# A change to a kernel

A Trainium2 kernel in raw Bass. Each change is traced through the code before it is run; then its result is given, and at the end why.

## The inputs

From the reference program:

~~~python
kernel_name = 'mk_hybrid_d1_jaxref_r8_f080b5'
_drawn_inputs = setup_inputs
def setup_inputs(seed: int=0):
    np.random.seed(seed)
    _w = jnp.asarray
    def _L0_attn_a_setup():
        import jax, jax.numpy as jnp
        import numpy as np
        EMB, KDIM, B, S = (128, 64, 8, 256)
        key = jax.random.key(seed)
        kx, kq, kk, kv1, kv2 = jax.random.split(key, 5)
        def xavier(k, shape):
            fan_in, fan_out = shape
            lim = (6.0 / (fan_in + fan_out)) ** 0.5
            return jax.random.uniform(k, shape, jnp.float32, -lim, lim)
        return {'x': jax.random.normal(kx, (B, S, EMB), jnp.float32), 'w_q': xavier(kq, (EMB, KDIM)), 'w_k': xavier(kk, (EMB, KDIM)), 'w_v1': xavier(kv1, (EMB, KDIM)), 'w_v2': xavier(kv2, (KDIM, EMB))}
    _L0_attn_a_in = _L0_attn_a_setup()
    def _L0_attn_b_setup():
        import math
        import jax, jax.numpy as jnp
        import numpy as np
        B, C, D = (4, 256, 128)
        DQ = DV = 64
        H = 16
        key = jax.random.key(seed)
        kx, kq, kk, kv, kw = jax.random.split(key, 5)
        x = jax.random.normal(kx, (B, C, D), dtype=jnp.float32)
        Q = jax.random.normal(kq, (DQ, D, H), dtype=jnp.float32) / math.sqrt(D)
        K = jax.random.normal(kk, (DQ, D, H), dtype=jnp.float32) / math.sqrt(D)
        V = jax.random.normal(kv, (DV, D, H), dtype=jnp.float32) / math.sqrt(D)
        W = jax.random.normal(kw, (D, DV, H), dtype=jnp.float32) / math.sqrt(DV)
        return {'x': x, 'Q': Q, 'K': K, 'V': V, 'W': W}
    _L0_attn_b_in = _L0_attn_b_setup()
    def _L0_ffn_setup():
        import jax, jax.numpy as jnp
        import numpy as np
        TOP_K = 2
        key = jax.random.key(seed)
        ks = jax.random.split(key, 5)
        B, S, D, H, E = (2, 256, 128, 352, 8)
        x = jax.random.normal(ks[0], (B, S, D), dtype=jnp.float32)
        Wg = jax.random.normal(ks[1], (E, D), dtype=jnp.float32) * 0.02
        W1 = jax.random.normal(ks[2], (E, H, D), dtype=jnp.float32) * 0.02
        W2 = jax.random.normal(ks[3], (E, H, D), dtype=jnp.float32) * 0.02
        W3 = jax.random.normal(ks[4], (E, D, H), dtype=jnp.float32) * 0.02
        return {'x': x, 'Wg': Wg, 'W1': W1, 'W2': W2, 'W3': W3}
    _L0_ffn_in = _L0_ffn_setup()
    _d = {'L0_attn_a_x': _L0_attn_a_in['x'], 'L0_attn_a_w_q': _L0_attn_a_in['w_q'], 'L0_attn_a_w_k': _L0_attn_a_in['w_k'], 'L0_attn_a_w_v1': _L0_attn_a_in['w_v1'], 'L0_attn_a_w_v2': _L0_attn_a_in['w_v2'], 'L0_attn_b_Q': _L0_attn_b_in['Q'], 'L0_attn_b_K': _L0_attn_b_in['K'], 'L0_attn_b_V': _L0_attn_b_in['V'], 'L0_attn_b_W': _L0_attn_b_in['W'], 'L0_ffn_Wg': _L0_ffn_in['Wg'], 'L0_ffn_W1': _L0_ffn_in['W1'], 'L0_ffn_W2': _L0_ffn_in['W2'], 'L0_ffn_W3': _L0_ffn_in['W3']}
    _x0 = _d['L0_attn_a_x']
    _d['L0_attn_a_x'] = jax.random.normal(jax.random.fold_in(jax.random.key(seed), 1), (8, 512, 128), dtype=_x0.dtype)
    del _x0
    return _d
def setup_inputs(seed=0):
    import zlib
    import numpy as np
    out = dict(_drawn_inputs(seed))
    spreads = {}
    factors = {'L0_attn_b_Q': 8.0,
     'L0_attn_b_K': 8.0,
     'L0_ffn_Wg': 7.452,
     'L0_ffn_W1': 6.702,
     'L0_ffn_W2': 6.659,
     'L0_ffn_W3': 6.679}
    for name, (base, spread) in spreads.items():
        noise = np.random.default_rng([zlib.crc32(name.encode()), seed]).standard_normal(out[name].shape)
        drawn = base * np.exp(spread * noise) if base else spread * noise
        out[name] = jnp.asarray(drawn.astype(out[name].dtype))
    for name, factor in factors.items():
        out[name] = (out[name] * factor).astype(out[name].dtype)
    return out
~~~

## The kernel

This version passes the check below. Parts that the changes do not touch are left out, as marked.

~~~python
import concourse.bass as bass
from concourse import mybir
from contextlib import ExitStack
F32 = mybir.dt.float32
F32R = mybir.dt.float32r
BF16 = mybir.dt.bfloat16
ALU = mybir.AluOpType
ACT = mybir.ActivationFunctionType
AX = mybir.AxisListType
P = 128
NB, T, D = 8, 512, 128
QT = T // P
KD = 64
NH = 16
NP = NH // 2
NE, EH = 8, 352
NC = 3
EC = NE * NC
LAST = EH - 2 * P
EHP = 2848
EPS = 1e-5
MASKED = -3.0e38
P_AT = [0, 128, 384, 768]
# ... lines 24 to 29 stand in the diff
    if not isinstance(value, int) or value > 0:
        eng.wait_ge(sem, value)
def wait_apart(nc, dve, g, sem, value):
    wait(dve, sem, value)
    if not isinstance(value, int):
        nc.vector.memset(g.unused[:], 0.0)
def tokens(b):
    return bass.ds(b * T, T)
def tile(b, t):
    return b * QT + t
def three_passes(nc, out, st, mv, start, stop):
    nc.tensor.matmul(out, st[0], mv[0], start=start, stop=False)
    nc.tensor.matmul(out, st[0], mv[1], start=False, stop=False)
    return nc.tensor.matmul(out, st[1], mv[0], start=False, stop=stop)
# ... lines 44 to 51 left out
class Norm:
    def __init__(self, nc, ctx, name, xn=None):
        sb = lambda n, s, d: ctx.enter_context(nc.sbuf_tensor(f"{name}_{n}", s, d))
        sem = lambda n: ctx.enter_context(nc.semaphore(f"{name}_{n}"))
        self.stats = sb("stats", [P, QT, 6], F32)
        self.mv = sb("mv", [P, QT, 2], F32)
        self.veps = sb("veps", [P, QT], F32)
        self.rstd = sb("rstd", [P, QT], F32)
        self.xn = sb("xn", [P, T], F32) if xn is None else xn
# ... lines 61 to 64 left out
        self.xn_done = sem("xn_done")
        self.xnt_full = sem("xnt_full")
        self.hi_done = sem("hi_done")
        self.lo_done = sem("lo_done")
def norm_stats(nc, dve, g, n, b):
    for t in range(QT):
        nc.vector.bn_stats(n.stats[:, t, :], g.x_tok[:, tile(b, t), :]).then_inc(n.stats_done, 1)
    wait(dve, n.rstd_done, b)
    wait_apart(nc, dve, g, n.stats_done, b * QT + QT)
    for t in range(QT):
        nc.vector.bn_aggr(n.mv[:, t, :], n.stats[:, t, :]).then_inc(n.mv_done, 1)
def norm_rstd(nc, pool, g, n, b):
    wait(pool, n.xn_done, b * QT)
    pool.wait_ge(n.mv_done, b * QT + QT)
# ... lines 79 to 88 stand in the diff
def norm_transpose(nc, pe, g, n, b, bank):
    pe.wait_ge(n.xn_done, b * QT + QT)
    for t in range(QT):
        last = nc.tensor.transpose(bank[:, t * P:t * P + P], n.xn[:, t * D:t * D + D], g.ident[:])
    last.then_inc(n.xnt_full, 1)
def norm_hi(nc, act, g, n, b, bank):
    act.wait_ge(n.xnt_full, b + 1)
    nc.scalar.activation(g.xn_hi[:, tokens(b)], bank[:], ACT.Copy).then_inc(n.hi_done, 1)
def norm_lo(nc, dve, g, n, b, bank):
    dve.wait_ge(n.hi_done, b + 1)
    nc.vector.tensor_tensor(g.xn_lo[:, tokens(b)], bank[:], g.xn_hi[:, tokens(b)].bitcast(F32),
                            ALU.subtract).then_inc(n.lo_done, 1)
def prepare(nc, g, ins):
    x, w_q, w_k, w_v1, w_v2, Q, K, V, W, Wg, W1, W2, W3 = ins
    with ExitStack() as ctx:
        sb = lambda n, s, d: ctx.enter_context(nc.sbuf_tensor(n, s, d))
        pb = lambda n: ctx.enter_context(nc.psum_tensor(n, [P, 512], F32))
# ... lines 106 to 115 left out
        bank = [pb(f"prep_bank{i}") for i in range(4)]
        x_in = [sem(f"x_in{b}") for b in range(NB)]
# ... lines 118 to 135 left out
        for i, (parts, scale) in enumerate(((g.b_q, 1.0 / 128), (g.b_k, 1.0), (g.b_v, 1.0))):
            raw = qkv_raw[i][:].rearrange("p q h -> p h q")
            hi, lo = (part[:].rearrange("p (h q) -> p h q", h=NH) for part in parts)
# ... lines 139 to 146 left out
        for c in range(0, EC, 4):
            at = [(c + k) // NC * EH + (c + k) % NC * P for k in range(4)]
# ... lines 149 to 201 left out
        def _(dve):
            dve.wait_ge(consts, 13)
            for i in range(4):
                raw, scale, hi, lo, loaded, count = direct[i]
# ... lines 206 to 220 left out
            for i in range(4, len(direct)):
                raw, scale, hi, lo, loaded, count = direct[i]
# ... lines 223 to 230 left out
        def _(act):
            act.wait_ge(consts, 13)
            for i in range(4):
                raw, scale, hi, lo, loaded, count = direct[i]
                act.wait_ge(loaded, count)
                nc.scalar.activation(hi, raw, ACT.Copy, scale=scale).then_inc(direct_hi, 1)
            with act.Fori(0, NB) as b:
                norm_hi(nc, act, g, n, b, norm_bank[0])
            for i in range(4, len(direct)):
                raw, scale, hi, lo, loaded, count = direct[i]
                act.wait_ge(loaded, count)
                nc.scalar.activation(hi, raw, ACT.Copy, scale=scale).then_inc(direct_hi, 1)
            for i, (tiles, loaded, count, hi, lo) in enumerate(groups):
                act.wait_ge(turned, i + 1)
                nc.scalar.activation(hi, bank[i % 4][:, 0:len(tiles) * tiles[0][2]], ACT.Copy).then_inc(turned_hi, 1)
        @block.tensor
        def _(pe):
# ... lines 248 to 252 left out
            for i, (tiles, loaded, count, hi, lo) in enumerate(groups):
                pe.wait_ge(loaded, count)
                wait(pe, turned_lo, i - 3)
                for k, (src, ident, width) in enumerate(tiles):
                    last = nc.tensor.transpose(bank[i % 4][:, k * width:k * width + width], src, ident)
                last.then_inc(turned, 1)
class Head:
    def __init__(self, nc, ctx, name, g, probs, v_cols):
        sb = lambda n, s, d: ctx.enter_context(nc.sbuf_tensor(f"{name}_{n}", s, d))
        pb = lambda n: ctx.enter_context(nc.psum_tensor(f"{name}_{n}", [P, 512], F32))
        sem = lambda n: ctx.enter_context(nc.semaphore(f"{name}_{n}"))
        self.ident, self.ident_bf, self.mask = g.ident, g.ident_bf, g.mask
        self.probs = [sb(f"probs{i}", [P, NPT], F32) for i in range(probs)]
        self.pt = (sb("pt_hi", [P, NPT], F32R), sb("pt_lo", [P, NPT], F32R))
        self.neg_max = sb("neg_max", [P, QT], F32)
        self.sums = sb("sums", [P, QT], F32)
        self.recip = sb("recip", [P, QT], F32)
        self.v = sb("v", [P, v_cols], F32R)
        self.y = sb("y", [P, T], F32)
# ... lines 272 to 282 stand in the diff
        self.s_full = sem("s_full")
        self.max_done = sem("max_done")
        self.exp_done = sem("exp_done")
        self.recip_done = sem("recip_done")
        self.probs_done = sem("probs_done")
        self.pv_full = sem("pv_full")
        self.low_done = sem("low_done")
        self.y_done = sem("y_done")
        self.y_hi_done = sem("y_hi_done")
        self.y_lo_done = sem("y_lo_done")
        self.z_full = sem("z_full")
        self.z_done = sem("z_done")
        self.zt_full = sem("zt_full")
        self.x_done = sem("x_done")
        self.x_cur_in = sem("x_cur_in")
def split_hi(nc, act, hd, r, n, dst, src=lambda bank: bank[:]):
    act.wait_ge(hd.filled, r + 1)
    nc.scalar.activation(dst, src(hd.ring[n % 3]), ACT.Copy).then_inc(hd.ring_hi, 1)
# ... lines 301 to 310 stand in the diff
                last = nc.tensor.transpose(hd.ring[(n + k) % 3][:, to:to + P],
                                           probs[:, P_AT[i] + j * P:P_AT[i] + j * P + P], hd.ident[:])
        last.then_inc(hd.filled, 1)
def head_transposed_hi(nc, act, hd, r, n):
    for k, (_, at, width) in enumerate(PT_BANKS):
        split_hi(nc, act, hd, r + k, n + k, hd.pt[0][:, at:at + width], lambda bank: bank[:, 0:width])
def head_transposed_lo(nc, dve, hd, r, n):
# ... lines 318 to 336 stand in the diff
    dve.wait_ge(hd.exp_done, u * QT + QT)
    wait(dve, hd.probs_done, u * QT)
    nc.vector.reciprocal(hd.recip[:], hd.sums[:]).then_inc(hd.recip_done, 1)
def head_probs(nc, pool, hd, u, probs):
    pool.wait_ge(hd.recip_done, u + 1)
    for i in range(QT):
        part = probs[:, P_AT[i]:P_AT[i] + (i + 1) * P]
        nc.gpsimd.tensor_tensor(part, part, hd.recip[:, i:i + 1].to_broadcast([P, (i + 1) * P]),
                                ALU.mult).then_inc(hd.probs_done, 1)
def head_pv(nc, pe, hd, u, r_end, v_at):
    pe.wait_ge(hd.ring_lo, r_end)
    wait(pe, hd.y_done, u)
    for j in range(QT):
        v = hd.v[:, v_at(j):v_at(j) + 2 * KD]
        for part in range(2):
            last = nc.tensor.matmul(hd.pv_bank[:, j * P:T], v, hd.pt[part][:, PT_AT[j]:PT_AT[j] + T - j * P],
                                    start=(j == 0 and part == 0), stop=(j == QT - 1 and part == 1))
    last.then_inc(hd.pv_full, 1)
def head_low(nc, act, hd, u, row, split):
    act.wait_ge(hd.pv_full, u + 1)
    wait(act, hd.y_lo_done, split)
    nc.scalar.activation(hd.y[row:row + KD, :], hd.pv_bank[KD:P, :], ACT.Copy).then_inc(hd.low_done, 1)
def head_y(nc, dve, hd, u, row):
    dve.wait_ge(hd.low_done, u + 1)
    y = hd.y[row:row + KD, :]
    nc.vector.tensor_tensor(y, hd.pv_bank[0:KD, :], y, ALU.add).then_inc(hd.y_done, 1)
def output_copy(nc, act, hd, b):
    act.wait_ge(hd.z_full, b + 1)
    nc.scalar.activation(hd.z[:], hd.z_bank[:], ACT.Copy).then_inc(hd.z_done, 1)
# ... lines 366 to 377 stand in the diff
    for part, src in zip(hd.x_cur, (g.xn_hi, g.xn_lo)):
        sp.dma_start(part[:].bitcast(F32), src[:, tokens(b)].bitcast(F32)).then_inc(hd.x_cur_in, 16)
def attention_a(nc, g):
    RA = 6
    with ExitStack() as ctx:
        hd = Head(nc, ctx, "a", g, 1, QT * 2 * KD)
        sb = lambda n, s, d: ctx.enter_context(nc.sbuf_tensor(n, s, d))
        n = Norm(nc, ctx, "n1", hd.z)
        q_stack = sb("q_stack", [P, T], F32R)
        k_twice = (sb("k_twice_hi", [P, T], F32R), sb("k_twice_lo", [P, T], F32R))
# ... lines 388 to 400 left out
        def _(sp):
            load_x_cur(sp, g, hd, 0)
            with sp.Fori(1, NB) as b:
                sp.wait_ge(hd.filled, t_at(b - 1) + 4)
                load_x_cur(sp, g, hd, b)
        @block.gpsimd
        def _(pool):
            def body(b):
                if live(b):
                    head_probs(nc, pool, hd, b, hd.probs[0])
                if live(b - 3):
                    norm_rstd(nc, pool, g, n, b - 3)
            steps(pool, body)
        @block.tensor
# ... lines 415 to 431 stand in the diff
                        last = three_passes(nc, hd.ring[2][:, t * KD:t * KD + KD],
                                            [x[:, t * P:t * P + P] for x in hd.x_cur],
                                            [g.a_wv1[0][:], g.a_wv1[1][:]], True, True)
                    last.then_inc(hd.filled, 1)
                if live(b):
                    for k, w in enumerate((g.a_wq, g.a_wk)):
                        wait(pe, hd.ring_lo, b * RA + k - 2)
                        three_passes(nc, hd.ring[k][:], [w[0][:], w[1][:]],
# ... lines 440 to 462 stand in the diff
                    head_transposed_hi(nc, act, hd, t_at(b - 1), 2)
                    split_hi(nc, act, hd, t_at(b - 1) + 3, 2, v_parts[0], v_bank)
                if live(b):
                    split_hi(nc, act, hd, b * RA, 0, q_stack[:])
                    split_hi(nc, act, hd, b * RA + 1, 1, k_twice[0][:])
                if live(b - 3):
                    output_copy(nc, act, hd, b - 3)
                if live(b - 2):
# ... lines 471 to 483 stand in the diff
                    head_transposed_lo(nc, dve, hd, t_at(b - 1), 2)
                    split_lo(nc, dve, hd, t_at(b - 1) + 3, 2, v_parts[1], v_parts[0], v_bank)
                if live(b):
                    dve.wait_ge(hd.ring_hi, b * RA + 1)
                    nc.vector.tensor_tensor(q_stack[KD:P, :], hd.ring[0][KD:P, :], q_stack[KD:P, :].bitcast(F32),
                                            ALU.subtract).then_inc(hd.ring_lo, 1)
                    split_lo(nc, dve, hd, b * RA + 1, 1, k_twice[1][:], k_twice[0][:])
                if live(b - 2):
                    dve.wait_ge(hd.y_hi_done, b - 1)
# ... lines 493 to 499 stand in the diff
                    norm_stats(nc, dve, g, n, b - 3)
                    norm_apply(nc, dve, g, n, b - 3)
            steps(dve, body)
def experts(nc, g, name, out=None):
    with ExitStack() as ctx:
        sb = lambda n, s, d: ctx.enter_context(nc.sbuf_tensor(f"{name}_{n}", s, d))
        pb = lambda n: ctx.enter_context(nc.psum_tensor(f"{name}_{n}", [P, 512], F32))
        sem = lambda n: ctx.enter_context(nc.semaphore(f"{name}_{n}"))
# ... lines 508 to 513 left out
        scores = sb("scores", [P, QT * NE], F32)
# ... lines 515 to 543 left out
        def _(pe):
            def turn(b, e):
# ... lines 546 to 551 left out
                for t in range(QT):
                    last = nc.tensor.transpose(turn_bank[:, t * P:t * P + P], y_sb[:, t * P:t * P + P], g.ident[:])
                last.then_inc(y_turned, 1)
            def body(b):
                for c in range(EC):
                    m = b * EC + c
                    e, k = divmod(c, NC)
                    if live(b):
                        mv = [x[:, tokens(b)] for x in (g.xn_hi, g.xn_lo)]
# ... lines 561 to 596 left out
            def body(b):
                for c in range(EC):
                    m = b * EC + c
                    if live(b):
                        act.wait_ge(gate_full, m + 1)
                        wait(act, hidden_done, m - 1)
                        nc.scalar.activation(act_gate[c % 2][:], gate_bank[c % 2][:], ACT.Silu).then_inc(silu_done, 1)
                        if c == 4:
                            act.wait_ge(sc_full, b + 1)
                            nc.scalar.activation(scores_t[:], turn_bank[:], ACT.Copy).then_inc(sc_copied, 1)
                    b1, c1 = lagging(b, c, 1)
                    if live(b1):
                        act.wait_ge(hidden_done, m)
                        wait(act, chunk_done, m - 3)
                        nc.scalar.activation(hidden_parts[c1 % 3][0][:], hidden[c1 % 2][:],
                                             ACT.Copy).then_inc(hi_done, 1)
                    b5, c5 = lagging(b, c, 5)
                    if c5 % NC == 0 and live(b5):
                        e5 = c5 // NC
                        act.wait_ge(chunk_done, b5 * EC + c5 + NC)
                        wait(act, y_turned, b5 * NE + e5)
                        nc.scalar.activation(y_sb[:], y_bank[e5 % 2][:], ACT.Copy).then_inc(y_copied, 1)
                    if out is None and c == 8 and live(b - 1):
                        norm_hi(nc, act, g, n, b - 1, turn_bank)
            each_sequence(act, body)
        @block.vector
        def _(dve):
# ... lines 624 to 655 left out
            def body(b):
                for c in range(EC):
                    m = b * EC + c
                    if live(b):
                        dve.wait_ge(up_full, m + 1)
                        dve.wait_ge(silu_done, m + 1)
                        wait(dve, lo_done, m - 1)
                        nc.vector.tensor_tensor(hidden[c % 2][:], act_gate[c % 2][:], up_bank[c % 2][:],
                                                ALU.mult).then_inc(hidden_done, 1)
                    b1, c1 = lagging(b, c, 1)
                    if live(b1):
                        dve.wait_ge(hi_done, m)
                        hi, lo = hidden_parts[c1 % 3]
# ... lines 669 to 691 left out
        def _(sp):
            if out is not None:
                with sp.Fori(0, NB) as b:
                    sp.wait_ge(added, b * NE + NE)
                    sp.dma_start(out[bass.ds(b * T, T), :].rearrange("(t p) d -> p t d", p=P),
                                 g.x_tok[:, bass.ds(b * QT, QT), :]).then_inc(stored, 16)
                sp.wait_ge(stored, NB * 16)
# ... lines 699 to 717 stand in the diff
        hd = Head(nc, ctx, "b", g, 2, 2 * VW)
        sb = lambda n, s, d: ctx.enter_context(nc.sbuf_tensor(n, s, d))
        n = Norm(nc, ctx, "n3", hd.z)
        q = (sb("q_hi", [P, T], F32R), sb("q_lo", [P, T], F32R))
# ... lines 722 to 890 stand in the diff
    with ExitStack() as ctx:
        sb = lambda n, s, d: ctx.enter_context(nc.sbuf_tensor(n, s, d))
        pair = lambda n, s: (sb(f"{n}_hi", s, F32R), sb(f"{n}_lo", s, F32R))
        g.x_tok = sb("x_tok", [P, NB * QT, D], F32)
        g.xn_hi, g.xn_lo = pair("xn", [P, NB * T])
        g.w1, g.w2 = pair("w1", [P, EHP]), pair("w2", [P, EHP])
        g.w3 = pair("w3", [P, EC * P])
        g.wg = pair("wg", [P, P])
        g.b_q, g.b_k, g.b_v = (pair(f"b_{c}", [P, NH * KD]) for c in "qkv")
        g.b_w = pair("b_w", [P, NP * P])
        g.ident = sb("ident", [P, P], F32)
        g.ident_bf = sb("ident_bf", [P, P], BF16)
        g.mask = sb("mask", [P, P], BF16)
        g.earlier = sb("earlier", [P, NE, NE], F32)
# ... lines 905 to 919 left out
def kernel(**inputs):
# ... lines 921 to 926 left out
    for name in _INS:
        a = _np.ascontiguousarray(inputs[name])
        arrays[f"in_{name}_dram"] = a
        args.append(nc.dram_tensor(f"in_{name}_dram", a.shape, _mybir.dt.from_np(a.dtype), kind="ExternalInput").ap())
# ... lines 931 to 934 left out
~~~

## The check

Each version is built for the chip and then run in the instruction-level simulator with its race detector on. The run must end, and the outputs must be finite and agree with the reference within bounds. A version can fail by a data race, a semaphore race, a deadlock, NaN or inf, wrong values, a read of memory that it has not written, or a refusal by the build. The simulator fills memory that was never written with NaN and refuses most reads of bytes that still belong to an earlier tile.

## Change 1, to the kernel above

~~~diff
--- before.py
+++ after.py
@@ -24,6 +24,8 @@
 PT_AT = {0: 0, 1: 512, 3: 896, 2: 1024}
 PT_BANKS = [((0,), 0, 512), ((1, 3), 512, 512), ((2,), 1024, 256)]
 NPT = 1280
+S_GROUPS = ((0, 1), (2,), (3,))
+S_AT = {0: (0, 0), 1: (0, P), 2: (1, 0), 3: (2, 0)}
 def live(b):
     return not isinstance(b, int) or 0 <= b < NB
 def wait(eng, sem, value):
@@ -79,10 +81,11 @@
     nc.gpsimd.tensor_tensor(n.veps[:], n.mv[:, :, 1], g.eps[:], ALU.add).then_inc(n.veps_done, 1)
     pool.wait_ge(n.veps_done, b + 1)
     nc.gpsimd.tensor_tensor(n.rstd[:], n.veps[:], g.minus_half[:], ALU.pow).then_inc(n.rstd_done, 1)
-def norm_apply(nc, dve, g, n, b):
+def norm_apply(nc, dve, g, n, b, xn_free=False):
     dve.wait_ge(n.rstd_done, b + 1)
     dve.wait_ge(n.mv_done, b * QT + QT)
-    wait(dve, n.xnt_full, b)
+    if not xn_free:
+        wait(dve, n.xnt_full, b)
     for t in range(QT):
         nc.vector.tensor_scalar(n.xn[:, t * D:t * D + D], g.x_tok[:, tile(b, t), :], n.mv[:, t, 0:1], n.rstd[:, t:t + 1],
                                 ALU.subtract, ALU.mult).then_inc(n.xn_done, 1)
@@ -272,11 +275,10 @@
         self.y_parts = (sb("y_hi", [P, T], F32R), sb("y_lo", [P, T], F32R))
         self.z = sb("z", [P, T], F32)
         self.x_cur = (sb("x_cur_hi", [P, T], F32R), sb("x_cur_lo", [P, T], F32R))
-        self.s_bank = [pb(f"s_bank{i}") for i in range(2)]
+        self.s_bank = [pb(f"s_bank{i}") for i in range(len(S_GROUPS))]
         self.ring = [pb(f"ring{i}") for i in range(3)]
         self.pv_bank = pb("pv_bank")
         self.z_bank = pb("z_bank")
-        self.aux_bank = pb("aux_bank")
         self.filled = sem("filled")
         self.ring_hi = sem("ring_hi")
         self.ring_lo = sem("ring_lo")
@@ -301,10 +303,10 @@
 def split_lo(nc, dve, hd, r, n, dst, hi, src=lambda bank: bank[:]):
     dve.wait_ge(hd.ring_hi, r + 1)
     nc.vector.tensor_tensor(dst, src(hd.ring[n % 3]), hi.bitcast(F32), ALU.subtract).then_inc(hd.ring_lo, 1)
-def head_transpose(nc, pe, hd, u, probs, r, n):
+def head_transpose(nc, pe, hd, u, probs, bank_free, n):
     pe.wait_ge(hd.probs_done, u * QT + QT)
     for k, (key_tiles, at, width) in enumerate(PT_BANKS):
-        wait(pe, hd.ring_lo, r + k - 2)
+        bank_free(k)
         for j in key_tiles:
             for i in range(j, QT):
                 to = PT_AT[j] - at + (i - j) * P
@@ -318,19 +320,24 @@
     for k, (_, at, width) in enumerate(PT_BANKS):
         split_lo(nc, dve, hd, r + k, n + k, hd.pt[1][:, at:at + width], hd.pt[0][:, at:at + width],
                  lambda bank: bank[:, 0:width])
+def s_tile(hd, i, at=0):
+    bank, col = S_AT[i]
+    return hd.s_bank[bank][:, col + at:col + (i + 1) * P]
+def s_free(pe, hd, u, group):
+    wait(pe, hd.exp_done, (u - 1) * QT + S_GROUPS[group][-1] + 1)
 def head_mask(nc, hd, i):
-    return nc.tensor.matmul(hd.s_bank[i % 2][:, i * P:i * P + P], hd.ident_bf[:], hd.mask[:],
-                            start=False, stop=True)
-def head_max(nc, dve, hd, u):
-    for i in range(QT):
-        dve.wait_ge(hd.s_full, u * QT + i + 1)
-        nc.vector.tensor_reduce(hd.neg_max[:, i:i + 1], hd.s_bank[i % 2][:, 0:(i + 1) * P], AX.X, ALU.max,
+    return nc.tensor.matmul(s_tile(hd, i, i * P), hd.ident_bf[:], hd.mask[:], start=False, stop=True)
+def head_max(nc, dve, hd, u, group):
+    dve.wait_ge(hd.s_full, u * len(S_GROUPS) + group + 1)
+    for i in S_GROUPS[group]:
+        nc.vector.tensor_reduce(hd.neg_max[:, i:i + 1], s_tile(hd, i), AX.X, ALU.max,
                                 negate=True).then_inc(hd.max_done, 1)
-def head_exp(nc, act, hd, u, probs):
-    wait(act, hd.recip_done, u)
-    for i in range(QT):
+def head_exp(nc, act, hd, u, group, probs):
+    if group == 0:
+        wait(act, hd.recip_done, u)
+    for i in S_GROUPS[group]:
         act.wait_ge(hd.max_done, u * QT + i + 1)
-        nc.scalar.activation(probs[:, P_AT[i]:P_AT[i] + (i + 1) * P], hd.s_bank[i % 2][:, 0:(i + 1) * P],
+        nc.scalar.activation(probs[:, P_AT[i]:P_AT[i] + (i + 1) * P], s_tile(hd, i),
                              ACT.Exp, bias=hd.neg_max[:, i:i + 1],
                              accum_out=hd.sums[:, i:i + 1]).then_inc(hd.exp_done, 1)
 def head_recip(nc, dve, hd, u):
@@ -366,12 +373,12 @@
 def output_transpose(nc, pe, hd, b):
     pe.wait_ge(hd.z_done, b + 1)
     for t in range(QT):
-        last = nc.tensor.transpose(hd.aux_bank[:, t * P:t * P + P], hd.z[:, t * P:t * P + P], hd.ident[:])
+        last = nc.tensor.transpose(hd.z_bank[:, t * P:t * P + P], hd.z[:, t * P:t * P + P], hd.ident[:])
     last.then_inc(hd.zt_full, 1)
 def output_add(nc, dve, g, hd, b):
     dve.wait_ge(hd.zt_full, b + 1)
     rows = g.x_tok[:, bass.ds(b * QT, QT), :]
-    nc.vector.tensor_tensor(rows, rows, hd.aux_bank[:].rearrange("p (t d) -> p t d", t=QT),
+    nc.vector.tensor_tensor(rows, rows, hd.z_bank[:].rearrange("p (t d) -> p t d", t=QT),
                             ALU.add).then_inc(hd.x_done, 1)
     wait_apart(nc, dve, g, hd.x_done, b + 1)
 def load_x_cur(sp, g, hd, b):
@@ -415,17 +422,12 @@
         def _(pe):
             def body(b):
                 if live(b - 4):
-                    norm_transpose(nc, pe, g, n, b - 4, hd.aux_bank)
-                if live(b - 3):
-                    pe.wait_ge(hd.y_lo_done, b - 2)
-                    wait(pe, hd.z_done, b - 3)
-                    three_passes(nc, hd.z_bank[:], [w[:] for w in g.a_wv2], [y[0:KD, :] for y in hd.y_parts],
-                                 True, True).then_inc(hd.z_full, 1)
+                    norm_transpose(nc, pe, g, n, b - 4, hd.z_bank)
                 if live(b - 2):
                     head_pv(nc, pe, hd, b - 2, t_at(b - 2) + 4, lambda j: j * 2 * KD)
                 if live(b - 1):
                     r = t_at(b - 1)
-                    head_transpose(nc, pe, hd, b - 1, hd.probs[0], r, 2)
+                    head_transpose(nc, pe, hd, b - 1, hd.probs[0], lambda k: pe.wait_ge(hd.ring_lo, r + k - 2), 2)
                     pe.wait_ge(hd.ring_lo, r + 1)
                     pe.wait_ge(hd.x_cur_in, b * 32)
                     for t in range(QT):
@@ -440,23 +442,28 @@
                                      [x[:, tokens(b)] for x in (g.xn_hi, g.xn_lo)], True,
                                      True).then_inc(hd.filled, 1)
                 if live(b - 3):
+                    pe.wait_ge(hd.y_lo_done, b - 2)
                     wait(pe, n.lo_done, b - 3)
-                    output_transpose(nc, pe, hd, b - 3)
+                    three_passes(nc, hd.z_bank[:], [w[:] for w in g.a_wv2], [y[0:KD, :] for y in hd.y_parts],
+                                 True, True).then_inc(hd.z_full, 1)
                 if live(b):
                     pe.wait_ge(hd.ring_lo, b * RA + 2)
-                    for i in range(QT):
-                        wait(pe, hd.exp_done, b * QT + i - 1)
-                        keys = (i + 1) * P
-                        for part in range(2):
-                            nc.tensor.matmul(hd.s_bank[i % 2][:, 0:keys], q_stack[:, i * P:i * P + P],
-                                             k_twice[part][:, 0:keys], start=(part == 0), stop=False)
-                        head_mask(nc, hd, i).then_inc(hd.s_full, 1)
+                    for group, tiles in enumerate(S_GROUPS):
+                        s_free(pe, hd, b, group)
+                        for i in tiles:
+                            for part in range(2):
+                                nc.tensor.matmul(s_tile(hd, i), q_stack[:, i * P:i * P + P],
+                                                 k_twice[part][:, 0:(i + 1) * P], start=(part == 0), stop=False)
+                            last = head_mask(nc, hd, i)
+                        last.then_inc(hd.s_full, 1)
+                if live(b - 3):
+                    output_transpose(nc, pe, hd, b - 3)
             steps(pe, body)
         @block.scalar
         def _(act):
             def body(b):
                 if live(b - 4):
-                    norm_hi(nc, act, g, n, b - 4, hd.aux_bank)
+                    norm_hi(nc, act, g, n, b - 4, hd.z_bank)
                 if live(b - 2):
                     head_low(nc, act, hd, b - 2, 0, b - 2)
                 if live(b - 1):
@@ -471,13 +478,14 @@
                     act.wait_ge(hd.y_done, b - 1)
                     nc.scalar.activation(hd.y_parts[0][0:KD, :], hd.y[0:KD, :], ACT.Copy).then_inc(hd.y_hi_done, 1)
                 if live(b):
-                    head_exp(nc, act, hd, b, hd.probs[0])
+                    for group in range(len(S_GROUPS)):
+                        head_exp(nc, act, hd, b, group, hd.probs[0])
             steps(act, body)
         @block.vector
         def _(dve):
             def body(b):
                 if live(b - 4):
-                    norm_lo(nc, dve, g, n, b - 4, hd.aux_bank)
+                    norm_lo(nc, dve, g, n, b - 4, hd.z_bank)
                 if live(b - 2):
                     head_y(nc, dve, hd, b - 2, 0)
                 if live(b - 1):
@@ -493,7 +501,8 @@
                     nc.vector.tensor_tensor(hd.y_parts[1][0:KD, :], hd.y[0:KD, :], hd.y_parts[0][0:KD, :].bitcast(F32),
                                             ALU.subtract).then_inc(hd.y_lo_done, 1)
                 if live(b):
-                    head_max(nc, dve, hd, b)
+                    for group in range(len(S_GROUPS)):
+                        head_max(nc, dve, hd, b, group)
                     head_recip(nc, dve, hd, b)
                 if live(b - 3):
                     output_add(nc, dve, g, hd, b - 3)
@@ -699,19 +708,22 @@
 def attention_b(nc, g):
     VQ = 4
     VW = QT * VQ * 2 * KD
-    turn_at, qk_at, v_at, at = [], {}, {}, 0
-    for h in range(NH):
-        if h % 2 and h < NH - 1:
-            qk_at[(h + 1) // 2] = at
+    NORM = 7
+    NORM_BANKS = ((0, 2), (2, 3), (3, 4))
+    slots = [NH - 1, *range(NH - 1)]
+    turn_at, qk_at, v_at, at = {}, {}, {}, 0
+    for h in slots:
+        if h % 2:
+            qk_at[(h + 1) // 2 % NP] = at
             at += 2
-        turn_at.append(at)
+        turn_at[h] = at
         at += 3
-        if h == 0:
-            qk_at[0] = at
-            at += 2
         if h % VQ == 0:
             v_at[h // VQ] = at
             at += 2
+        if h == NORM:
+            norm_at = at
+            at += len(NORM_BANKS)
     RB = at
     assert RB % 3 == 0
     with ExitStack() as ctx:
@@ -722,169 +734,190 @@
         k = (sb("k_hi", [P, T], F32R), sb("k_lo", [P, T], F32R))
         block = ctx.enter_context(nc.Block())
         def entry(b, at):
-            return b * RB - 3 + at
+            if isinstance(b, int) and b == 0:
+                return at - sum(3 for gone in (turn_at[NH - 1], turn_at[0], norm_at) if at > gone)
+            if isinstance(b, int) and b == NB:
+                kept = (turn_at[NH - 1], turn_at[0], norm_at)
+                return NB * RB - 9 + sum(min(3, at - k) for k in kept if at > k)
+            return b * RB - 9 + at
+        def bank_free(pe, b, at):
+            wait(pe, hd.ring_lo, entry(b, at) - (0 if isinstance(b, int) and b == NB else 2))
         def v_parts(quarter, i):
             v = hd.v[:, quarter % 2 * VW + i * VW // 2:quarter % 2 * VW + (i + 1) * VW // 2]
             v = v.rearrange("p (h c) -> p h c", c=2 * KD)
             return v[:, :, 0:KD], v[:, :, KD:2 * KD], lambda bank: bank[:].rearrange("p (h c) -> p h c", c=KD)
         def head_at(b, h, lag):
-            return (b, h - lag) if h >= lag else (b - 1, h - lag + NH)
+            b, h = (b, h - lag) if h >= lag else (b - 1, h - lag + NH)
+            return b, h, b * NH + h
+        def norm_xn(part, b, tiles):
+            return part[:, bass.ds(b * T + tiles[0] * P, (tiles[1] - tiles[0]) * P)]
+        def norm_width(tiles):
+            return lambda bank: bank[:, 0:(tiles[1] - tiles[0]) * P]
         @block.sync
         def _(sp):
             load_x_cur(sp, g, hd, 0)
             with sp.Fori(1, NB) as b:
-                sp.wait_ge(hd.filled, entry(b - 1, qk_at[NP - 1] + 2))
+                sp.wait_ge(hd.filled, entry(b - 1, v_at[NH // VQ - 1] + 2))
                 load_x_cur(sp, g, hd, b)
         @block.gpsimd
         def _(pool):
-            def body(b):
-                for h in range(NH):
+            def body(step):
+                for h in slots:
+                    b = step - 1 if h == NH - 1 else step
+                    if live(b - 1) and h == 4:
+                        norm_rstd(nc, pool, g, n, b - 1)
                     if live(b):
                         head_probs(nc, pool, hd, b * NH + h, hd.probs[h % 2])
-                    if live(b - 1) and h == 3:
-                        norm_rstd(nc, pool, g, n, b - 1)
             each_sequence(pool, body)
         @block.tensor
         def _(pe):
-            def project(b, p):
+            def project(step, b, p):
                 for i, w in enumerate((g.b_q, g.b_k)):
-                    r = entry(b, qk_at[p] + i)
-                    wait(pe, hd.ring_lo, r - 2)
-                    three_passes(nc, hd.ring[(qk_at[p] + i) % 3][:], [v[:, p * P:p * P + P] for v in w],
-                                 [x[:] for x in hd.x_cur], True, True).then_inc(hd.filled, 1)
+                    at = qk_at[p] + i
+                    bank_free(pe, step, at)
+                    three_passes(nc, hd.ring[at % 3][:], [v[:, p * P:p * P + P] for v in w],
+                                 [x[:, tokens(b)] for x in (g.xn_hi, g.xn_lo)], True, True).then_inc(hd.filled, 1)
             def values(b, quarter):
+                if quarter == 0:
+                    pe.wait_ge(hd.x_cur_in, b * 32 + 32)
                 cols = slice(quarter * VQ * KD, (quarter + 1) * VQ * KD)
                 for i in range(2):
-                    r = entry(b, v_at[quarter] + i)
-                    wait(pe, hd.ring_lo, r - 2)
+                    at = v_at[quarter] + i
+                    bank_free(pe, b, at)
                     for j in range(2):
                         t = 2 * i + j
-                        last = three_passes(nc, hd.ring[(v_at[quarter] + i) % 3][:, j * VQ * KD:(j + 1) * VQ * KD],
+                        last = three_passes(nc, hd.ring[at % 3][:, j * VQ * KD:(j + 1) * VQ * KD],
                                             [x[:, t * P:t * P + P] for x in hd.x_cur],
                                             [v[:, cols] for v in g.b_v], True, True)
                     last.then_inc(hd.filled, 1)
-            def scores(b, h):
-                if h % 2 == 0:
-                    pe.wait_ge(hd.ring_lo, entry(b, qk_at[h // 2] + 2))
+            def scores(step, b, h, group):
+                if h % 2 == 0 and group == 0:
+                    pe.wait_ge(hd.ring_lo, entry(step, qk_at[h // 2] + 2))
                 rows = slice(h % 2 * KD, h % 2 * KD + KD)
-                for i in range(QT):
-                    wait(pe, hd.exp_done, (b * NH + h) * QT + i - 1)
-                    keys = (i + 1) * P
+                s_free(pe, hd, b * NH + h, group)
+                for i in S_GROUPS[group]:
                     st = [v[rows, i * P:i * P + P] for v in q]
-                    mv = [v[rows, 0:keys] for v in k]
-                    three_passes(nc, hd.s_bank[i % 2][:, 0:keys], st, mv, True, False)
-                    head_mask(nc, hd, i).then_inc(hd.s_full, 1)
-            def body(b):
-                for h in range(NH):
-                    u = b * NH + h
-                    b2, h2 = head_at(b, h, 2)
-                    b1, h1 = head_at(b, h, 1)
-                    if live(b) and h:
-                        scores(b, h)
-                    if live(b) and h % 2 and h < NH - 1:
-                        project(b, (h + 1) // 2)
+                    mv = [v[rows, 0:(i + 1) * P] for v in k]
+                    three_passes(nc, s_tile(hd, i), st, mv, True, False)
+                    last = head_mask(nc, hd, i)
+                last.then_inc(hd.s_full, 1)
+            def head_products(step, b, h, u):
+                made_in = turn_at[(h + 1) % NH]
+                made = entry(step - 1 if h == NH - 3 else step, made_in + 3)
+                v0 = h // VQ % 2 * VW + h % VQ * 2 * KD
+                head_pv(nc, pe, hd, u, made, lambda j: v0 + j * VQ * 2 * KD)
+            def output(b, p):
+                pe.wait_ge(hd.y_lo_done, b * NP + p + 1)
+                if p == 0:
+                    wait(pe, hd.x_done, b)
+                last = three_passes(nc, hd.z_bank[:], [w[:, p * P:p * P + P] for w in g.b_w],
+                                    [y[:] for y in hd.y_parts], p == 0, p == NP - 1)
+                if p == NP - 1:
+                    last.then_inc(hd.z_full, 1)
+            def norm_turned(b):
+                pe.wait_ge(n.xn_done, b * QT + QT)
+                for k, tiles in enumerate(NORM_BANKS):
+                    bank_free(pe, b + 1, norm_at + k)
+                    for t in range(*tiles):
+                        last = nc.tensor.transpose(hd.ring[(norm_at + k) % 3][:, (t - tiles[0]) * P:(t - tiles[0] + 1) * P],
+                                                   n.xn[:, t * D:t * D + D], g.ident[:])
+                    last.then_inc(hd.filled, 1)
+            def body(step):
+                for h in slots:
+                    b = step - 1 if h == NH - 1 else step
+                    b1, h1, u1 = head_at(b, h, 1)
+                    b2, h2, u2 = head_at(b, h, 2)
+                    b4, h4, u4 = head_at(b, h, 4)
+                    if live(b):
+                        for group in range(3):
+                            scores(step, b, h, group)
+                    if h % 2 and live(step):
+                        project(step, step, (h + 1) // 2 % NP)
                     if live(b2):
-                        v0 = h2 // VQ % 2 * VW + h2 % VQ * 2 * KD
-                        r_end = entry(b, turn_at[h - 1] + 3) if h else entry(b - 1, turn_at[NH - 1] + 3)
-                        head_pv(nc, pe, hd, u - 2, r_end, lambda j: v0 + j * VQ * 2 * KD)
+                        head_products(step, b2, h2, u2)
                     if live(b1):
-                        head_transpose(nc, pe, hd, u - 1, hd.probs[h1 % 2], entry(b, turn_at[h]), turn_at[h])
-                    if live(b) and h == 0:
-                        pe.wait_ge(hd.x_cur_in, b * 32 + 32)
-                        project(b, 0)
+                        head_turned = turn_at[h]
+                        head_transpose(nc, pe, hd, u1, hd.probs[h1 % 2], lambda k: bank_free(pe, step, head_turned + k),
+                                       head_turned)
+                    if live(b - 1) and h == 3:
+                        output_transpose(nc, pe, hd, b - 1)
                     if live(b) and h % VQ == 0:
                         values(b, h // VQ)
-                    b4, h4 = head_at(b, h, 4)
-                    if h4 % 2 == 0 and live(b4):
-                        p = h4 // 2
-                        pe.wait_ge(hd.y_lo_done, b4 * NP + p + 1)
-                        if p == 0:
-                            wait(pe, hd.z_done, b4)
-                        last = three_passes(nc, hd.z_bank[:], [w[:, p * P:p * P + P] for w in g.b_w],
-                                            [y[:] for y in hd.y_parts], p == 0, p == NP - 1)
-                        if p == NP - 1:
-                            last.then_inc(hd.z_full, 1)
-                    if live(b) and h == 0:
-                        scores(b, 0)
-                    if live(b - 1) and h == 3:
-                        output_transpose(nc, pe, hd, b - 1)
-                    if live(b - 1) and h == 6:
-                        norm_transpose(nc, pe, g, n, b - 1, hd.aux_bank)
+                    if live(b4) and h4 % 2 == 0:
+                        output(b4, h4 // 2)
+                    if live(b - 1) and h == NORM:
+                        norm_turned(b - 1)
             each_sequence(pe, body)
         @block.scalar
         def _(act):
-            def project_hi(b, p):
-                for i, v in enumerate((q, k)):
-                    split_hi(nc, act, hd, entry(b, qk_at[p] + i), qk_at[p] + i, v[0][:])
-            def body(b):
-                for h in range(NH):
-                    u = b * NH + h
-                    b3, h3 = head_at(b, h, 3)
-                    if live(b) and h:
-                        head_exp(nc, act, hd, u, hd.probs[h % 2])
-                    if live(b) and h % 2 and h < NH - 1:
-                        project_hi(b, (h + 1) // 2)
-                    b2, h2 = head_at(b, h, 2)
+            def body(step):
+                for h in slots:
+                    b = step - 1 if h == NH - 1 else step
+                    b2, h2, u2 = head_at(b, h, 2)
+                    b3, h3, u3 = head_at(b, h, 3)
+                    if live(b):
+                        for group in range(3):
+                            head_exp(nc, act, hd, b * NH + h, group, hd.probs[h % 2])
+                    if h % 2 and live(step):
+                        at = qk_at[(h + 1) // 2 % NP]
+                        for i, v in enumerate((q, k)):
+                            split_hi(nc, act, hd, entry(step, at + i), at + i, v[0][:])
                     if live(b2):
-                        head_low(nc, act, hd, u - 2, h2 % 2 * KD, b2 * NP + h2 // 2)
+                        head_low(nc, act, hd, u2, h2 % 2 * KD, b2 * NP + h2 // 2)
+                    if live(b - 1) and h == 3:
+                        output_copy(nc, act, hd, b - 1)
                     if live(head_at(b, h, 1)[0]):
-                        head_transposed_hi(nc, act, hd, entry(b, turn_at[h]), turn_at[h])
-                    if live(b) and h == 0:
-                        project_hi(b, 0)
+                        head_transposed_hi(nc, act, hd, entry(step, turn_at[h]), turn_at[h])
                     if live(b) and h % VQ == 0:
                         for i in range(2):
                             hi, lo, bank = v_parts(h // VQ, i)
-                            split_hi(nc, act, hd, entry(b, v_at[h // VQ] + i), v_at[h // VQ] + i, hi, bank)
-                    if h3 % 2 == 0 and live(b3):
-                        act.wait_ge(hd.y_done, u - 1)
+                            split_hi(nc, act, hd, entry(step, v_at[h // VQ] + i), v_at[h // VQ] + i, hi, bank)
+                    if live(b3) and h3 % 2 == 0:
+                        act.wait_ge(hd.y_done, u2 + 1)
                         nc.scalar.activation(hd.y_parts[0][:], hd.y[:], ACT.Copy).then_inc(hd.y_hi_done, 1)
-                    if live(b) and h == 0:
-                        head_exp(nc, act, hd, u, hd.probs[0])
-                    if live(b - 1) and h == 2:
-                        output_copy(nc, act, hd, b - 1)
-                    if live(b - 1) and h == 6:
-                        norm_hi(nc, act, g, n, b - 1, hd.aux_bank)
+                    if live(b - 1) and h == NORM:
+                        for k_, tiles in enumerate(NORM_BANKS):
+                            split_hi(nc, act, hd, entry(step, norm_at + k_), norm_at + k_,
+                                     norm_xn(g.xn_hi, b - 1, tiles), norm_width(tiles))
             each_sequence(act, body)
         @block.vector
         def _(dve):
-            def project_lo(b, p):
-                for i, v in enumerate((q, k)):
-                    split_lo(nc, dve, hd, entry(b, qk_at[p] + i), qk_at[p] + i, v[1][:], v[0][:])
-            def body(b):
-                for h in range(NH):
+            def body(step):
+                for h in slots:
+                    b = step - 1 if h == NH - 1 else step
                     u = b * NH + h
-                    b3, h3 = head_at(b, h, 3)
-                    b2, h2 = head_at(b, h, 2)
-                    if live(b) and h:
-                        head_max(nc, dve, hd, u)
-                    if live(b) and h % 2 and h < NH - 1:
-                        project_lo(b, (h + 1) // 2)
+                    b2, h2, u2 = head_at(b, h, 2)
+                    b3, h3, u3 = head_at(b, h, 3)
+                    if live(b):
+                        for group in range(3):
+                            head_max(nc, dve, hd, u, group)
+                    if h % 2 and live(step):
+                        at = qk_at[(h + 1) // 2 % NP]
+                        for i, v in enumerate((q, k)):
+                            split_lo(nc, dve, hd, entry(step, at + i), at + i, v[1][:], v[0][:])
+                    if live(b):
+                        head_recip(nc, dve, hd, u)
                     if live(b2):
-                        head_y(nc, dve, hd, u - 2, h2 % 2 * KD)
-                    if live(b) and h:
-                        head_recip(nc, dve, hd, u)
+                        head_y(nc, dve, hd, u2, h2 % 2 * KD)
                     if live(head_at(b, h, 1)[0]):
-                        head_transposed_lo(nc, dve, hd, entry(b, turn_at[h]), turn_at[h])
-                    if live(b) and h == 0:
-                        project_lo(b, 0)
+                        head_transposed_lo(nc, dve, hd, entry(step, turn_at[h]), turn_at[h])
                     if live(b) and h % VQ == 0:
                         for i in range(2):
                             hi, lo, bank = v_parts(h // VQ, i)
-                            split_lo(nc, dve, hd, entry(b, v_at[h // VQ] + i), v_at[h // VQ] + i, lo, hi, bank)
-                    if h3 % 2 == 0 and live(b3):
+                            split_lo(nc, dve, hd, entry(step, v_at[h // VQ] + i), v_at[h // VQ] + i, lo, hi, bank)
+                    if live(b3) and h3 % 2 == 0:
                         dve.wait_ge(hd.y_hi_done, b3 * NP + h3 // 2 + 1)
                         nc.vector.tensor_tensor(hd.y_parts[1][:], hd.y[:], hd.y_parts[0][:].bitcast(F32),
                                                 ALU.subtract).then_inc(hd.y_lo_done, 1)
-                    if live(b) and h == 0:
-                        head_max(nc, dve, hd, u)
-                        head_recip(nc, dve, hd, u)
                     if live(b - 1) and h == 3:
                         output_add(nc, dve, g, hd, b - 1)
                         norm_stats(nc, dve, g, n, b - 1)
                     if live(b - 1) and h == 5:
-                        norm_apply(nc, dve, g, n, b - 1)
-                    if live(b - 1) and h == 6:
-                        norm_lo(nc, dve, g, n, b - 1, hd.aux_bank)
+                        norm_apply(nc, dve, g, n, b - 1, xn_free=True)
+                    if live(b - 1) and h == NORM:
+                        for k_, tiles in enumerate(NORM_BANKS):
+                            split_lo(nc, dve, hd, entry(step, norm_at + k_), norm_at + k_, norm_xn(g.xn_lo, b - 1, tiles),
+                                     norm_xn(g.xn_hi, b - 1, tiles), norm_width(tiles))
             each_sequence(dve, body)
 def build(nc, ins, out):
     g = Shared()
~~~

### Trace

1. The diff in order.
 - New constants `S_GROUPS`, `S_AT`.
 - `norm_apply` gains `xn_free`.
 - `Head` has three `s_bank`s and no `aux_bank`.
 - `head_transpose` takes `bank_free`.
 - `s_tile`, `s_free`, and grouped mask, max and exp.
 - The output transpose and add use `z_bank`.
 - `attention_a` reorders PE work on `z_bank`.
 - `attention_b` has new slots, ring numbering, `entry`, norm through the ring, and head 15 handled in the following step.

2. PSUM space: 3 score banks, 3 ring banks, pv and z make 8 banks of 2 KiB, exactly the eight available. SBUF names do not grow.

3. Score tiles. Tile 0 takes bank 0 columns 0:128, tile 1 bank 0 columns 128:384, tile 2 bank 1 0:384, tile 3 bank 2 0:512. The mask uses `s_tile(hd, i, i * P)`, so tile 1 masks 256:384. Does tile 1's start clear tile 0's bits? It does, but tile 0's passes and mask are already finished, and data stays. Accumulation holds.

4. Score reuse. `s_free` waits for exp_done >= (u-1)*4 + 2, 3, 4 for the three groups. At u=0 these are -2, -1, 0 and are skipped. At u=1 they are 2, 3, 4, each group's last exp. The same waits protect `neg_max`, since max(u) follows s_full(u). s_full counts 3 per head and `head_max` waits u*3+group+1, which matches.

5. Do ACT and DVE touch bank 0 together? `head_exp` waits max_done >= u*4+1 for tile 0, and DVE then reduces tile 1 in the same bank. Both are reads, at different columns. The data and has_written bits are unaffected by order. The Trainium skill's PSUM page says that two reading engines on one bank and quadrant do collide on the chip. No wait separates exp 0 from max 1. Whether the simulator's detector counts a read against a read is not settled by the printed lines. This stays open as a risk.

6. `attention_a`, z_bank. Body b: `norm_transpose(b-4)` waits xn_done, which follows DVE's `output_add(b-4)`, the previous reader. Then the products of b-3 wait `n.lo_done` b-3, so `norm_lo(b-4)` has read. At b=3 the wait is 0 and skipped, with no earlier user. ACT's copy waits z_full, and PE's transpose of z precedes that, so shared `hd.z`/`n.xn` is free. `output_transpose` waits z_done before overwriting z_bank. ACT issues the copy before exp and DVE adds after recip, so there is no cycle. The removed z_done wait is covered by lo_done.

7. The lambda in `attention_a` calls `pe.wait_ge` with r+k-2. The old wait allowed a non-positive value to be skipped. `q` and `k` are entries b*6 and b*6+1, and bank argument 2 puts the transposes after them, so r is 2 at b=1 and the values are 0, 1, 2. A wait for 0 is met at once.

8. `attention_b` numbering, slots 15, 0..14: qk0=0, turn15=2, turn0=5, v0=8, qk1=10, turn1=12, turn2=15, qk2=18, turn3=20, turn4=23, v1=26, qk3=28, turn5=30, turn6=33, qk4=36, turn7=38, norm=41, turn8=44, v2=47, qk5=49, turn9=51, turn10=54, qk6=57, turn11=59, turn12=62, v3=65, qk7=67, turn13=69, turn14=72. RB=75, a multiple of 3.

9. `entry`. Step 0 lacks turn15, turn0 and norm, so 66 entries. entry(0,8)=2, following the two projections. entry(1,0)=66, correct. At step 8 only those three blocks exist: entry(8,2)=591, entry(8,5)=594, entry(8,41)=597, ending at 600. Is the bank then wrong, since 591%3=0 but the index is 2%3? `bank_free` there waits for the full count, so every older entry is evacuated. Does that wait stall within a block? `filled` is incremented per k, so ACT and DVE drain each entry before the next. It moves on.

10. Products of head 13 run in slot 15: entry(step-1, 75) is 66 at step 1 and 591 at step 8, the end of turn14. Head 14 waits entry(step, 5), head 15 entry(step, 8). The v halves: quarter 3 is read until slot 1 of the next step and its half is rewritten in slot 4; quarter 2's half is rewritten in slot 0, after head 11's products in slot 13. All ordered through PE and `filled`.

11. q and k. Slot 15 scores head 15, then projects pair 0 of the step; the splits overwrite q, k only after `filled`, behind those scores. Head 0 waits entry(step, 2). Projection reads `g.xn` tokens of the step, which norm rewrites only in the next step. `x_cur` is reloaded after entry(b-1, 67), the end of v3: 58 at b=1, matching entry(0,67). `values(b,0)` waits x_cur_in b*32+32.

12. Probabilities and y. exp(h) overwrites probs[h%2] after s_full(h), which follows the transposes of h-2. y for pair 0 is split in slot 3 after y_done of head 1, and PE uses it in slot 4. y_hi for pair 1 in slot 5 waits for head 3's y, whose products follow the slot 4 output. `head_low` waits for the previous pair's y_lo.

13. z in b. Pair 7 finishes in slot 2, ACT copies in slot 3, PE transposes in slot 3 after z_done, and DVE adds in slot 3. Pair 0 of the new batch in slot 4 waits x_done b, so the bank is free. Does `xn_free=True` expose `hd.z`? DVE already waited zt_full in slot 3, which follows the previous `norm_turned` on PE. Closed.

14. Norm timing: stats in slot 3, rstd on Pool before slot 4's probabilities, apply in slot 5, transposes in slot 7 after xn_done. The ring splits write tokens 0:256, 256:384, 384:512. `hi_done` and `lo_done` have no waiter left in b.

15. Cycle check of slot h. PE: scores, project, products h-2, transposes h-1. ACT and DVE follow that order; recip(h) comes after the q/k splits, which ACT issues after exp(h). exp(h) needs recip(h-1), already issued. In step 8, slot 15 has scores of batch 7 and no projection on all three engines, consistently.

16. Forecast: numbering, banks and handoffs close. The riskiest new access is exp of tile 0 beside max of tile 1 in score bank 0. No wait closes it; only that both are reads of disjoint columns does, so values are safe. If reads against reads are flagged, the run fails at the first head as a bank conflict. A pass is judged more likely.

Verdict before the run: it passes the check (chance of passing: 64 in 100).

### Result

The version failed with a data race.

~~~text
PsumBankConflict: PSUM bank conflict (core 0): Activation READ(a_s_bank0) and the earlier DVE READ(a_s_bank0) both use PSUM bank 0, partitions 0-31, and nothing orders them: the earlier instruction is DVE instruction #144 and engine Activation is only synchronized with DVE instructions through #143.
Prior Instruction I-1256 : DVE TensorReduce out=[dt.float32@a_neg_max_set+1:[[4, 128], [1, 1]]] in=[dt.float32@a_s_bank0_set+128:[[512, 128], [1, 256]]] op=AluOpType.max axis=AxisListType.X negate=True  update:S[a_max_done]++1
Current Instruction I-1058 : ACT Activation wait:S[a_max_done]>=1 out=[dt.float32@a_probs0_set:[[1280, 128], [1, 128]], dt.float32@a_sums_set:[[4, 128], [1, 1]]] in=[dt.float32@a_s_bank0_set:[[512, 128], [1, 128]], dt.float32@a_neg_max_set:[[4, 128], [1, 1]], 1, 0] func=ActivationFunctionType.Exp  update:S[a_exp_done]++1
~~~

## Trying a fix

Step 5 found this: Activation I-1058 reads columns 0:128 of `a_s_bank0` after `a_max_done` >= 1, while DVE I-1256 (#144) reads 128:384; ACT is synchronized only through #143. A repair must make `head_exp` wait for its group's last maximum, which covers both attention kernels.

~~~diff
--- before.py
+++ after.py
@@ -336,6 +336,6 @@
     if group == 0:
         wait(act, hd.recip_done, u)
+    act.wait_ge(hd.max_done, u * QT + S_GROUPS[group][-1] + 1)
     for i in S_GROUPS[group]:
-        act.wait_ge(hd.max_done, u * QT + i + 1)
         nc.scalar.activation(probs[:, P_AT[i]:P_AT[i] + (i + 1) * P], s_tile(hd, i),
                              ACT.Exp, bias=hd.neg_max[:, i:i + 1],
~~~

For group 0 the wait becomes u*4+2, so both DVE reads of bank 0 precede both exponentials; groups 1 and 2 keep u*4+3 and u*4+4. DVE issues a group's maxima without waiting for its exponentials, so no cycle appears, and `s_free` still guards reuse. No memory is added. The remaining risk is a later fault in the new ring numbering or `z_bank` handoffs that the early stop hid; their printed waits close on recount. Chance of passing: 86 in 100.

The patched version passed the check.

The run confirms that the wait cures the bank 0 conflict and that no later fault fails the check; the patched version was not run on a chip. It gives up the overlap of tile 0's exp with tile 1's maximum; groups 1 and 2 keep their order. The cause's "A repair must make `head_exp` wait" is too strong: tile 1's maximum could instead wait for tile 0's exp.

## Why change 1 failed

Two engines may not access one PSUM bank and quadrant unordered, even when both only read: so the Trainium skill's PSUM page and the message. Before the change, `s_bank[i % 2]` put the next tile's maximum in the other bank, and the one after it followed `s_full`, raised after tile i's `exp_done`. On a chip the page measured such reads, disjoint columns included, raising `PSUM_COLLISION` with wrong data.

The trace in hindsight. Step 5 found the exact pair and cited the page, then left the case open: "Whether the simulator's detector counts a read against a read is not settled by the printed lines." The check's text does not name PSUM bank conflicts, but the page includes reads against reads. With "No wait separates exp 0 from max 1" already established, a failure should have been the forecast.

Step 16 then went wrong with "only that both are reads of disjoint columns does, so values are safe". The page contradicts this: disjoint columns of one bank still collide, and colliding readers mostly get wrong data. Its ranking put an unordered access below a guess about leniency.

Step 7 took r = 2 at b=1 although `t_at` is left out. The number still follows from the printed lines: q and k take entries 0 and 1 in body 0 and 6 and 7 in body 1, and the three transposes and the v entry fill 2 to 5. The ring numbers of steps 8 to 10 hold on recount, and the patched version passed with them unchanged.

To carry over. When a change packs several tiles into one PSUM bank, check that every two accesses to one bank and quadrant from different engines are ordered, in either direction, and not only those to the same tile. Treat two unordered reads of one bank and quadrant from different engines as a conflict, even at disjoint columns.
